# A change to a kernel

A Trainium2 kernel in raw Bass. Each change is traced through the code before it is run; then its result is given, and at the end why.

## The inputs

From the reference program:

~~~python
kernel_name = 'mk_dlrm_tower_d1_rec_r8_e23ac3'
~~~

The reference program's inputs, by name, type and shape:

~~~text
r_dense_features: float32 [512, 128]
ids: int32 [512, 26]
tbl_0: float32 [12500, 128]
tbl_1: float32 [1250, 128]
tbl_2: float32 [12500, 128]
tbl_3: float32 [1250, 128]
tbl_4: float32 [12500, 128]
tbl_5: float32 [12500, 128]
tbl_6: float32 [125000, 128]
tbl_7: float32 [12500, 128]
tbl_8: float32 [12500, 128]
tbl_9: float32 [1000, 128]
tbl_10: float32 [1250, 128]
tbl_11: float32 [1000, 128]
tbl_12: float32 [12500, 128]
tbl_13: float32 [1000, 128]
tbl_14: float32 [12500, 128]
tbl_15: float32 [12500, 128]
tbl_16: float32 [1000, 128]
tbl_17: float32 [1000, 128]
tbl_18: float32 [1250, 128]
tbl_19: float32 [1000, 128]
tbl_20: float32 [1000, 128]
tbl_21: float32 [1000, 128]
tbl_22: float32 [1000, 128]
tbl_23: float32 [1000, 128]
tbl_24: float32 [1000, 128]
tbl_25: float32 [1000, 128]
W_top1: float32 [607, 512]
b_top1: float32 [512]
W_top2: float32 [512, 256]
b_top2: float32 [256]
W_top3: float32 [256, 1]
~~~

## The kernel

This version passes the check below.

~~~python
from contextlib import ExitStack
import numpy as np
import concourse.bass as bass
from concourse import mybir
F32 = mybir.dt.float32
F32R = mybir.dt.float32r
I32 = mybir.dt.int32
I16 = mybir.dt.int16
ALU = mybir.AluOpType
ACT = mybir.ActivationFunctionType
P = 128
BATCH = 512
TABLES = 26
SLOTS = TABLES + 1
D = 128
TILES = BATCH // P
N1, N2 = 512, 256
N1_BLOCKS, N2_BLOCKS = N1 // P, N2 // P
ONEHOT_TABLES = [9, 11, 13, 16, 17, 19, 20, 21, 22, 23, 24, 25]
ONEHOT_ROWS = 1000
CHUNKS_1H = 8
PARTS_1H = ONEHOT_ROWS // CHUNKS_1H
PART_PIECES = [slice(0, PARTS_1H // 16 * 16), slice(PARTS_1H // 16 * 16, PARTS_1H)]
NH = len(ONEHOT_TABLES)
FULL = 7
FIRST_TILE = [0] * FULL + [1] * (NH - FULL)
RAW = 4
IDS_GROUPS = [range(0, 1), range(1, 2), range(2, 4), range(4, 8), range(8, NH)]
IDS_GROUP = [g for g, group in enumerate(IDS_GROUPS) for i in group]
LO_EVERY = CHUNKS_1H // 2
GATHER_TABLES = [t for t in range(TABLES) if t not in ONEHOT_TABLES] + ONEHOT_TABLES[FULL:]
NG = len(GATHER_TABLES)
SLOT_FEATURES = [0] + [t + 1 for t in GATHER_TABLES] + [t + 1 for t in ONEHOT_TABLES[:FULL]]
ONEHOT_SLOT = [SLOT_FEATURES.index(t + 1) for t in ONEHOT_TABLES]
GATHERED = [NG] + [NG - (NH - FULL)] * (TILES - 1)
FIRST_ROW = [sum(GATHERED[:t]) for t in range(TILES)]
def slot_groups(t):
    sizes = [4, 4, 4, 4, 3] if t == 0 else [4, 4, 4, 2] if t < TILES - 1 else [4, 4, 4, 1, 1]
    assert sum(sizes) == GATHERED[t]
    starts = [1 + sum(sizes[:g]) for g in range(len(sizes))]
    return [range(a, a + n) for a, n in zip(starts, sizes)]
GROUPS = [slot_groups(t) for t in range(TILES)]
QUAD = 32
QUADS = P // QUAD
COLUMNS = 2
PAIR = 2
GRAM_FILLS = 4
FILL = QUAD // GRAM_FILLS
ROW = SLOTS * QUAD
COLUMN_ROWS = P // COLUMNS // PAIR
EMB_ORDER = np.arange(BATCH).reshape(TILES, PAIR, COLUMNS, QUAD).transpose(0, 2, 3, 1).reshape(BATCH)
LANES = SLOTS - 1
HALF_LANES = LANES // 2
CHUNKS = 3
STEPS = (SLOTS + 1) // 2
RUNS = STEPS // CHUNKS
PAIR_READS = [(0, LANES, RUNS, 0, CHUNKS, 0, 1),
              (LANES * RUNS, HALF_LANES, 1, 0, 2, 0, STEPS - 1),
              (LANES * RUNS, HALF_LANES, 1, 2, 1, HALF_LANES, STEPS - 1)]
PAIR_PARTS = LANES * RUNS + HALF_LANES
PAIR_LOADS = QUADS + len(PAIR_READS) - 1
def pair_rows():
    place = {}
    for part, lanes, runs, chunk, chunks, i, k in PAIR_READS:
        for lane, run, c in np.ndindex(lanes, runs, chunks):
            place[(chunk + c, part + lane * runs + run)] = \
                divmod((SLOTS + 1) * (i + lane) + k + run * chunks + c, SLOTS)
    rows = [place[(c, p)] for c in range(CHUNKS) for p in range(PAIR_PARTS)]
    assert len({frozenset(r) for r in rows}) == len(rows) == SLOTS * (SLOTS - 1) // 2
    return rows
PAIR_ROWS = pair_rows()
ORDER = [("onehot", 0), ("onehot", 1), ("onehot", 2), ("transpose", 0, 0), ("onehot", 3), ("transpose", 0, 1),
         ("onehot", 4), ("transpose", 0, 2), ("onehot", 5), ("transpose", 0, 3), ("onehot", 6), ("transpose", 0, 4),
         ("onehot", 7), ("gram", 0), ("transpose", 1, 0), ("onehot", 8), ("transpose", 1, 1),
         ("onehot", 9), ("transpose", 1, 2), ("onehot", 10), ("transpose", 1, 3), ("transpose", 2, 0),
         ("onehot", 11), ("transpose", 2, 1), ("gram", 1), ("dense", 0), ("layer1", 0, 0), ("layer1", 0, 1),
         ("transpose", 2, 2), ("transpose", 2, 3),
         ("gram", 2), ("layer2", 0), ("dense", 1), ("layer3", 0), ("transpose", 3, 0),
         ("layer1", 1, 0), ("layer1", 1, 1), ("transpose", 3, 1), ("layer2", 1), ("dense", 2), ("layer3", 1),
         ("transpose", 3, 2), ("transpose", 3, 3), ("transpose", 3, 4),
         ("gram", 3), ("layer1", 2, 0), ("layer1", 2, 1), ("layer2", 2), ("dense", 3), ("layer3", 2),
         ("layer1", 3, 0), ("layer1", 3, 1), ("layer2", 3), ("layer3", 3)]
DENSE_PLACED_AFTER = ("onehot", 4)
UNITS = [s for s in ORDER if s[0] in ("onehot", "transpose")]
UNIT_OF = {s: u for u, s in enumerate(UNITS)}
WARM_UP = 8
def units_before_gram(t):
    n = sum(s in UNIT_OF for s in ORDER[:ORDER.index(("gram", t))])
    assert all(UNIT_OF[s] < n for s in UNITS if (FIRST_TILE[s[1]] if s[0] == "onehot" else s[1]) <= t)
    return n
def bank_turn(step):
    return [s for s in UNITS if s[0] == step[0]].index(step)
def units_before_reuse(step):
    kind = [s for s in UNITS if s[0] == step[0]]
    turn = kind.index(step)
    return UNIT_OF[kind[turn - 2]] + 1 if turn >= 2 else 0
def dlrm_tower(nc, dense, ids, onehot_ids, tables, w_pairs, w_dense, b1, w2, b2, w3, out):
    scratch = nc.dram_tensor("pair_scratch", [TILES * QUADS * COLUMN_ROWS * ROW], F32, kind="Internal").ap()
    with ExitStack() as ctx:
        def sb(name, shape, dt=F32):
            return ctx.enter_context(nc.sbuf_tensor(name, shape, dt))
        def sem(name):
            return ctx.enter_context(nc.semaphore(name))
        emb = sb("emb", [P, BATCH // PAIR, SLOTS, PAIR])
        dense_sb = sb("dense_sb", [P, BATCH])
        rows = sb("rows", [P, sum(GATHERED), D])
        gather_ids = sb("gather_ids", [P, TILES, NG], I32)
        match_ids = sb("match_ids", [P, NH, BATCH], I16)
        table_raw = sb("table_raw", [PARTS_1H, RAW, CHUNKS_1H * D])
        table_hi = sb("table_hi", [PARTS_1H, 2, CHUNKS_1H * D], F32R)
        table_lo = sb("table_lo", [PARTS_1H, 2, CHUNKS_1H * D], F32R)
        onehot = sb("onehot", [PARTS_1H, 2, CHUNKS_1H, BATCH], F32R)
        row_numbers_int = sb("row_numbers_int", [PARTS_1H, CHUNKS_1H], I32)
        row_numbers = sb("row_numbers", [PARTS_1H, CHUNKS_1H])
        act_warm_up = sb("act_warm_up", [PARTS_1H, 1])
        identity = sb("identity", [P, P])
        gram_rows = sb("gram_rows", [P, 2, PAIR, ROW])
        pairs = sb("pairs", [PAIR_PARTS, TILES, QUADS * CHUNKS * QUAD])
        w1_pairs = sb("w1_pairs", [PAIR_PARTS, CHUNKS, N1])
        w1_dense_parts = sb("w1_dense_parts", [P, 2, N1])
        w1_dense = sb("w1_dense", [P, N1])
        w2_sb = sb("w2_sb", [P, N1_BLOCKS, N2])
        w3_sb = sb("w3_sb", [P, N2_BLOCKS])
        b1_sb = sb("b1_sb", [P, N1_BLOCKS])
        b2_sb = sb("b2_sb", [P, N2_BLOCKS])
        hidden1 = sb("hidden1", [P, 2, N1_BLOCKS, P])
        hidden2 = sb("hidden2", [P, 2, N2_BLOCKS, P])
        y_sb = sb("y_sb", [1, BATCH])
        def psum(name):
            return ctx.enter_context(nc.psum_tensor(name, [P, 512], F32))
        onehot_bank = [psum(f"onehot_bank{i}") for i in range(2)]
        transpose_bank = [psum(f"transpose_bank{i}") for i in range(2)]
        gram_bank = [psum(f"gram_bank{i}") for i in range(2)]
        layer1_bank = [psum(f"layer1_bank{i}") for i in range(2)]
        hi_mirror = layer1_bank
        layer2_bank = onehot_bank
        def served(i):
            return slice(FIRST_TILE[i] * P, BATCH)
        def bank_of(step):
            return (onehot_bank if step[0] == "onehot" else transpose_bank)[bank_turn(step) % 2]
        def layer1_psum(n):
            return layer1_bank[n // 2][:, (n % 2) * P:(n % 2 + 1) * P]
        def layer2_psum(m):
            return layer2_bank[m][:, (TILES - 1) * P:]
        def y_psum(t):
            return layer2_bank[t == TILES - 1][0:1, t % (TILES - 1) * P:(t % (TILES - 1) + 1) * P]
        ids_loaded = sem("ids_loaded")
        dense_loaded = sem("dense_loaded")
        dense_placed = sem("dense_placed")
        match_ids_loaded = [sem(f"match_ids_loaded{g}") for g in range(len(IDS_GROUPS))]
        table_loaded = [sem(f"table_loaded{i}") for i in range(NH)]
        second_half_loaded = sem("second_half_loaded")
        dense_weights_loaded = sem("dense_weights_loaded")
        pair_weights_loaded = sem("pair_weights_loaded")
        weights23_loaded = sem("weights23_loaded")
        identity_zeroed = sem("identity_zeroed")
        identity_ready = sem("identity_ready")
        row_numbers_made = sem("row_numbers_made")
        row_numbers_ready = sem("row_numbers_ready")
        gathered = {(t, g): sem(f"gathered{t}_{g}") for t in range(TILES) for g in range(len(GROUPS[t]))}
        hi_ready = sem("hi_ready")
        hi_mirrored = sem("hi_mirrored")
        lo_halves = sem("lo_halves")
        onehot_ready = sem("onehot_ready")
        w1_dense_ready = sem("w1_dense_ready")
        unit_filled = sem("unit_filled")
        unit_copied = sem("unit_copied")
        gram_filled = sem("gram_filled")
        gram_copied_act = sem("gram_copied_act")
        gram_copied_dve = sem("gram_copied_dve")
        place_stored = {(t, j): sem(f"place_stored{t}_{j}") for t in range(TILES) for j in range(PAIR)}
        pool_pairs_loaded = sem("pool_pairs_loaded")
        pairs_loaded = [sem(f"pairs_loaded{t}") for t in range(TILES)]
        layer1_filled = sem("layer1_filled")
        hidden1_act = sem("hidden1_act")
        hidden1_dve = sem("hidden1_dve")
        layer2_filled = sem("layer2_filled")
        hidden2_act = sem("hidden2_act")
        hidden2_dve = sem("hidden2_dve")
        y_filled = sem("y_filled")
        y_copied = sem("y_copied")
        out_stored = sem("out_stored")
        block = ctx.enter_context(nc.Block())
        width = CHUNKS_1H * D
        def table_pieces(i):
            return [slice(0, width // 2), slice(width // 2, width)] if i == 0 else [slice(0, width)]
        def hi_done(i):
            return i + 2
        def copied_by_act(fill):
            return fill < GRAM_FILLS or fill % 2 == 0
        def gram_copied(fill):
            by_act = copied_by_act(fill)
            return (gram_copied_act if by_act else gram_copied_dve,
                    sum(copied_by_act(f) == by_act for f in range(fill + 1)))
        def wait_tile_copied(queue, t):
            queue.wait_ge(*gram_copied(GRAM_FILLS * (t + 1) - 2))
            queue.wait_ge(*gram_copied(GRAM_FILLS * (t + 1) - 1))
        def store_place(queue, t, place):
            size = COLUMNS * COLUMN_ROWS * ROW
            start = (t * PAIR + place) * size
            queue.dma_start(scratch[start:start + size].rearrange("(p x) -> p x", x=ROW),
                            gram_rows[place::PAIR, t % 2, place, :]).then_inc(place_stored[(t, place)], 16)
        def pair_source(t, q, i, k):
            return (t * QUADS + q) * COLUMN_ROWS * ROW + ((SLOTS + 1) * i + k) * QUAD
        def pair_place(t, part, parts, chunk, chunks):
            dst = pairs[part:part + parts, t, :].rearrange("i (q x) -> i q x", q=QUADS)
            return dst[:, :, chunk * QUAD:(chunk + chunks) * QUAD]
        def load_quad(queue, t, q, loaded):
            part, lanes, runs, chunk, chunks, i, k = PAIR_READS[0]
            source = bass.AP(scratch.tensor, pair_source(t, q, i, k),
                             [[(SLOTS + 1) * QUAD, lanes], [chunks * QUAD, runs], [1, chunks * QUAD]])
            queue.dma_start(pair_place(t, part, lanes * runs, chunk, chunks)[:, q, :], source).then_inc(loaded, 16)
        def load_last_step(queue, t, loaded, part, lanes, runs, chunk, chunks, i, k):
            source = bass.AP(scratch.tensor, pair_source(t, 0, i, k),
                             [[(SLOTS + 1) * QUAD, lanes], [COLUMN_ROWS * ROW, QUADS], [1, chunks * QUAD]])
            queue.dma_start(pair_place(t, part, lanes * runs, chunk, chunks), source).then_inc(loaded, 16)
        @block.sync
        def _(sp):
            def load_match_ids(g):
                group = IDS_GROUPS[g]
                part = onehot_ids[:, group[0] * BATCH:(group[-1] + 1) * BATCH]
                sp.dma_start(match_ids[:, group[0]:group[-1] + 1, :], part.to_broadcast([P, len(group) * BATCH])) \
                  .then_inc(match_ids_loaded[g], 16)
            def load_table(i):
                if i >= RAW:
                    sp.wait_ge(lo_halves, 2 * (i - RAW + 1))
                source = tables[ONEHOT_TABLES[i]].rearrange("(p c) d -> p (c d)", c=CHUNKS_1H)
                for half, loaded in zip(table_pieces(i), (table_loaded[i], second_half_loaded)):
                    for parts in PART_PIECES:
                        sp.dma_start(table_raw[parts, i % RAW, half], source[parts, half]).then_inc(loaded, 16)
            sp.dma_start(gather_ids[:, :, :], ids).then_inc(ids_loaded, 16)
            for i in range(NH):
                if i == IDS_GROUPS[IDS_GROUP[i]][0]:
                    load_match_ids(IDS_GROUP[i])
                load_table(i)
                if i == 4:
                    sp.dma_start(dense_sb[:, :], dense).then_inc(dense_loaded, 16)
            sp.dma_start(w1_dense_parts[:, :, :], w_dense).then_inc(dense_weights_loaded, 16)
            sp.dma_start(w1_pairs[:, :, :], w_pairs).then_inc(pair_weights_loaded, 16)
            sp.dma_start(b1_sb[:, :], b1).then_inc(pair_weights_loaded, 16)
            sp.dma_start(w2_sb[:, :, :], w2).then_inc(weights23_loaded, 16)
            sp.dma_start(b2_sb[:, :], b2).then_inc(weights23_loaded, 16)
            sp.dma_start(w3_sb[:, :], w3).then_inc(weights23_loaded, 16)
            for t in range(TILES):
                own = range(PAIR) if t < TILES - 1 else range(1)
                wait_tile_copied(sp, t)
                for place in own:
                    store_place(sp, t, place)
                for place in own:
                    sp.wait_ge(place_stored[(t, place)], 16)
                    for q in range(place * COLUMNS, (place + 1) * COLUMNS):
                        load_quad(sp, t, q, pairs_loaded[t])
                for place in range(len(own), PAIR):
                    sp.wait_ge(place_stored[(t, place)], 16)
                load_last_step(sp, t, pairs_loaded[t], *PAIR_READS[1])
                if t < TILES - 1:
                    load_last_step(sp, t, pairs_loaded[t], *PAIR_READS[2])
            sp.wait_ge(y_copied, 2)
            sp.dma_start(out.rearrange("n one -> one n"), y_sb[:, :]).then_inc(out_stored, 16)
            sp.wait_ge(out_stored, 16)
        @block.gpsimd
        def _(pool):
            nc.gpsimd.iota(row_numbers_int[:, :], pattern=[[1, CHUNKS_1H]], base=0,
                           channel_multiplier=CHUNKS_1H).then_inc(row_numbers_made, 1)
            nc.gpsimd.memset(identity[:, :], 0.0).then_inc(identity_zeroed, 1)
            pool.wait_ge(identity_zeroed, 1)
            nc.gpsimd.affine_select(out=identity[:, :], in_=identity[:, :], compare_op=ALU.not_equal,
                                    fill=1.0, base=0, pattern=[[-1, P]], channel_multiplier=1) \
                     .then_inc(identity_ready, 1)
            pool.wait_ge(ids_loaded, 16)
            for t in range(TILES):
                for g, group in enumerate(GROUPS[t]):
                    for slot in group:
                        pool.indirect_dma_start(
                            rows[:, FIRST_ROW[t] + slot - 1, :], None, tables[GATHER_TABLES[slot - 1]],
                            bass.IndirectOffsetOnAxis(ap=gather_ids[:, t, slot - 1:slot], axis=0),
                        ).then_inc(gathered[(t, g)], 16)
            t = TILES - 1
            wait_tile_copied(pool, t)
            store_place(pool, t, 1)
            pool.wait_ge(place_stored[(t, 1)], 16)
            for q in range(COLUMNS, QUADS):
                load_quad(pool, t, q, pool_pairs_loaded)
            pool.wait_ge(place_stored[(t, 0)], 16)
            load_last_step(pool, t, pool_pairs_loaded, *PAIR_READS[2])
        @block.tensor
        def _(pe):
            def fill_onehot(i):
                step = ("onehot", i)
                bank = bank_of(step)
                if units_before_reuse(step):
                    pe.wait_ge(unit_copied, units_before_reuse(step))
                pe.wait_ge(hi_ready, 1 if i == 0 else hi_done(i))
                for c in range(CHUNKS_1H):
                    if i == 0 and c == CHUNKS_1H // 2:
                        pe.wait_ge(hi_ready, hi_done(0))
                    pe.wait_ge(onehot_ready, i * CHUNKS_1H + c + 1)
                    nc.tensor.matmul(bank[:, served(i)], table_hi[:, i % 2, c * D:(c + 1) * D],
                                     onehot[:, i % 2, c, served(i)], start=(c == 0), stop=False)
                pe.wait_ge(lo_halves, 2 * (i + 1))
                for c in range(CHUNKS_1H):
                    last = nc.tensor.matmul(bank[:, served(i)], table_lo[:, i % 2, c * D:(c + 1) * D],
                                            onehot[:, i % 2, c, served(i)],
                                            start=False, stop=(c == CHUNKS_1H - 1))
                last.then_inc(unit_filled, 1)
            def fill_transpose(t, g):
                step = ("transpose", t, g)
                bank = bank_of(step)
                if units_before_reuse(step):
                    pe.wait_ge(unit_copied, units_before_reuse(step))
                pe.wait_ge(gathered[(t, g)], 16 * len(GROUPS[t][g]))
                for n, slot in enumerate(GROUPS[t][g]):
                    last = nc.tensor.transpose(bank[:, n * P:(n + 1) * P], rows[:, FIRST_ROW[t] + slot - 1, :], identity[:, :])
                last.then_inc(unit_filled, 1)
            def fill_gram(t):
                pe.wait_ge(unit_copied, units_before_gram(t))
                if t == 0:
                    pe.wait_ge(dense_placed, 1)
                for fill in range(GRAM_FILLS * t, GRAM_FILLS * (t + 1)):
                    if fill >= 2:
                        pe.wait_ge(*gram_copied(fill - 2))
                    for n in range(FILL):
                        for column in range(COLUMNS):
                            pair = (t * P + column * P // COLUMNS) // PAIR + (fill % GRAM_FILLS) * FILL + n
                            vectors = emb[:, pair, :, :].rearrange("d b j -> d (b j)")
                            last = nc.tensor.matmul(
                                gram_bank[fill % 2][column * P // COLUMNS:column * P // COLUMNS + PAIR * SLOTS,
                                                    n * PAIR * SLOTS:(n + 1) * PAIR * SLOTS],
                                vectors, vectors, start=True, stop=True)
                    last.then_inc(gram_filled, 1)
            def fill_dense(t):
                if t == 0:
                    pe.wait_ge(w1_dense_ready, 1)
                    pe.wait_ge(dense_loaded, 16)
                for n in range(N1_BLOCKS):
                    if t >= 1 and n % 2 == 0:
                        pe.wait_ge((hidden1_act, hidden1_dve)[n // 2], t)
                    nc.tensor.matmul(layer1_psum(n), w1_dense[:, n * P:(n + 1) * P], dense_sb[:, t * P:(t + 1) * P],
                                     start=(n % 2 == 0), stop=False, skip_group_check=True)
            def fill_layer1(t, half):
                if t == 0:
                    pe.wait_ge(pair_weights_loaded, 32)
                if t < TILES - 1:
                    pe.wait_ge(pairs_loaded[t], 16 * PAIR_LOADS)
                else:
                    pe.wait_ge(pairs_loaded[t], 16 * PAIR_LOADS // 2)
                    pe.wait_ge(pool_pairs_loaded, 16 * PAIR_LOADS // 2)
                moving = pairs[:, t, :].rearrange("i (q c s) -> i c q s", q=QUADS, c=CHUNKS)
                for n in range(2 * half, 2 * half + 2):
                    for c in range(CHUNKS):
                        last = nc.tensor.matmul(layer1_psum(n), w1_pairs[:, c, n * P:(n + 1) * P], moving[:, c],
                                                start=False, stop=(c == CHUNKS - 1), skip_group_check=True)
                last.then_inc(layer1_filled, 1)
            def fill_layer2(t):
                if t == 0:
                    pe.wait_ge(weights23_loaded, 48)
                for half in range(2):
                    pe.wait_ge((hidden1_act, hidden1_dve)[half], t + 1)
                    for m in range(N2_BLOCKS):
                        if t >= 1 and half == 0:
                            pe.wait_ge((hidden2_act, hidden2_dve)[m], t)
                        for n in (2 * half, 2 * half + 1):
                            last = nc.tensor.matmul(layer2_psum(m), w2_sb[:, n, m * P:(m + 1) * P],
                                                    hidden1[:, t % 2, n, :],
                                                    start=(n == 0), stop=(n == N1_BLOCKS - 1))
                        if half == 1:
                            last.then_inc(layer2_filled, 1)
            def fill_layer3(t):
                if t == TILES - 1:
                    pe.wait_ge(hidden2_dve, t + 1)
                for m in range(N2_BLOCKS):
                    pe.wait_ge((hidden2_act, hidden2_dve)[m], t + 1)
                    last = nc.tensor.matmul(y_psum(t), w3_sb[:, m:m + 1], hidden2[:, t % 2, m, :],
                                            start=(m == 0), stop=(m == N2_BLOCKS - 1))
                last.then_inc(y_filled, 1)
            pe.wait_ge(identity_ready, 1)
            for n in range(WARM_UP):
                nc.tensor.matmul(gram_bank[n % 2][:, n // 2 % 4 * P:(n // 2 % 4 + 1) * P], identity[:, :],
                                 identity[:, :], start=True, stop=True)
            for step in ORDER:
                if step[0] == "onehot":
                    fill_onehot(step[1])
                elif step[0] == "transpose":
                    fill_transpose(step[1], step[2])
                elif step[0] == "gram":
                    fill_gram(step[1])
                elif step[0] == "dense":
                    fill_dense(step[1])
                elif step[0] == "layer1":
                    fill_layer1(step[1], step[2])
                elif step[0] == "layer2":
                    fill_layer2(step[1])
                else:
                    fill_layer3(step[1])
        def gram_to_rows(engine, copy, fill):
            t, part = divmod(fill, GRAM_FILLS)
            engine.wait_ge(gram_filled, fill + 1)
            if t >= 2 and part < 2:
                for place in range(PAIR):
                    engine.wait_ge(place_stored[(t - 2, place)], 16)
            rows_of_tile = gram_rows[:, t % 2, :, :].rearrange("p j (b n) -> p j b n", n=QUAD)
            return copy(rows_of_tile[:, :, :, part * FILL:(part + 1) * FILL],
                        gram_bank[fill % 2][:, 0:FILL * PAIR * SLOTS].rearrange("p (n b j) -> p j b n", j=PAIR, b=SLOTS))
        @block.scalar
        def _(act):
            def convert_table(i):
                for half, loaded in zip(table_pieces(i), (table_loaded[i], second_half_loaded)):
                    act.wait_ge(loaded, 16 * len(PART_PIECES))
                    if i >= 2:
                        act.wait_ge(unit_filled, UNIT_OF[("onehot", i - 2)] + 1)
                    nc.scalar.copy(table_hi[:, i % 2, half], table_raw[:, i % RAW, half]).then_inc(hi_ready, 1)
            def mirror(i, half):
                if i >= 1:
                    act.wait_ge(lo_halves, 2 * (i - 1) + half + 1)
                act.wait_ge(hi_ready, hi_done(i))
                nc.scalar.copy(hi_mirror[half][0:PARTS_1H, :],
                               table_hi[:, i % 2, half * width // 2:(half + 1) * width // 2].bitcast(F32)) \
                         .then_inc(hi_mirrored, 1)
            act.wait_ge(row_numbers_ready, 1)
            nc.scalar.activation(act_warm_up[:, :], row_numbers[:, 0:1], ACT.Identity)
            convert_table(0)
            mirror(0, 0)
            mirror(0, 1)
            convert_table(1)
            mirror(1, 0)
            for step in ORDER:
                if step[0] == "onehot":
                    i = step[1]
                    if i + 1 < NH:
                        mirror(i + 1, 1)
                    act.wait_ge(unit_filled, UNIT_OF[step] + 1)
                    if i + 2 < NH:
                        convert_table(i + 2)
                    nc.scalar.copy(emb[:, FIRST_TILE[i] * P // PAIR:, ONEHOT_SLOT[i], :],
                                   bank_of(step)[:, served(i)].rearrange("d (n j) -> d n j", j=PAIR)) \
                             .then_inc(unit_copied, 1)
                    if i + 2 < NH:
                        mirror(i + 2, 0)
                    if step == DENSE_PLACED_AFTER:
                        act.wait_ge(dense_loaded, 16)
                        for place in range(PAIR):
                            last = nc.scalar.copy(
                                emb[:, :, 0, place].rearrange("d (t c n) -> d t c n", t=TILES, n=QUAD),
                                dense_sb[:, :].rearrange("d (t j c n) -> d t j c n", t=TILES, j=PAIR, n=QUAD)[:, :, place])
                        last.then_inc(dense_placed, 1)
                elif step[0] == "transpose":
                    _, t, g = step
                    slots = GROUPS[t][g]
                    act.wait_ge(unit_filled, UNIT_OF[step] + 1)
                    nc.scalar.copy(
                        emb[:, t * P // PAIR:(t + 1) * P // PAIR, slots[0]:slots[-1] + 1, :].rearrange("d s n j -> d n s j"),
                        bank_of(step)[:, 0:len(slots) * P].rearrange("d (n s j) -> d n s j", s=P // PAIR, j=PAIR),
                    ).then_inc(unit_copied, 1)
                elif step[0] == "gram":
                    t = step[1]
                    for fill in range(GRAM_FILLS * t, GRAM_FILLS * (t + 1)):
                        if copied_by_act(fill):
                            gram_to_rows(act, nc.scalar.copy, fill).then_inc(gram_copied_act, 1)
                elif step[0] == "layer1" and step[2] == 0:
                    t = step[1]
                    if t == 0:
                        act.wait_ge(pair_weights_loaded, 32)
                    act.wait_ge(layer1_filled, 2 * t + 1)
                    if t >= 2:
                        act.wait_ge(layer2_filled, 2 * (t - 1))
                    for n in (0, 1):
                        last = nc.scalar.activation(hidden1[:, t % 2, n, :], layer1_psum(n), ACT.Relu,
                                                    bias=b1_sb[:, n:n + 1])
                    last.then_inc(hidden1_act, 1)
                elif step[0] == "layer2":
                    t = step[1]
                    if t == 0:
                        act.wait_ge(weights23_loaded, 48)
                    act.wait_ge(layer2_filled, 2 * t + 1)
                    if t >= 2:
                        act.wait_ge(y_filled, t - 1)
                    nc.scalar.activation(hidden2[:, t % 2, 0, :], layer2_psum(0), ACT.Relu,
                                         bias=b2_sb[:, 0:1]).then_inc(hidden2_act, 1)
        @block.vector
        def _(dve):
            dve.wait_ge(row_numbers_made, 1)
            nc.vector.tensor_copy(row_numbers[:, :], row_numbers_int[:, :]).then_inc(row_numbers_ready, 1)
            dve.wait_ge(row_numbers_ready, 1)
            for i in range(NH):
                dve.wait_ge(match_ids_loaded[IDS_GROUP[i]], 16)
                if i >= 2:
                    dve.wait_ge(unit_filled, UNIT_OF[("onehot", i - 2)] + 1)
                for c in range(CHUNKS_1H):
                    nc.vector.tensor_scalar(onehot[:, i % 2, c, served(i)], match_ids[0:PARTS_1H, i, served(i)],
                                            row_numbers[:, c:c + 1], None, ALU.is_equal).then_inc(onehot_ready, 1)
                    if c % LO_EVERY == LO_EVERY - 1:
                        half = c // LO_EVERY
                        dve.wait_ge(hi_mirrored, 2 * i + half + 1)
                        piece = slice(half * width // 2, (half + 1) * width // 2)
                        nc.vector.tensor_tensor(table_lo[:, i % 2, piece], table_raw[:, i % RAW, piece],
                                                hi_mirror[half][0:PARTS_1H, :], ALU.subtract).then_inc(lo_halves, 1)
                if i == NH - 1:
                    dve.wait_ge(dense_weights_loaded, 16)
                    nc.vector.tensor_tensor(w1_dense[:, :], w1_dense_parts[:, 0, :], w1_dense_parts[:, 1, :],
                                            ALU.add).then_inc(w1_dense_ready, 1)
            for step in ORDER:
                if step[0] == "gram":
                    for fill in range(GRAM_FILLS * step[1], GRAM_FILLS * (step[1] + 1)):
                        if not copied_by_act(fill):
                            gram_to_rows(dve, nc.vector.tensor_copy, fill).then_inc(gram_copied_dve, 1)
                elif step[0] == "layer1" and step[2] == 1:
                    t = step[1]
                    if t == 0:
                        dve.wait_ge(pair_weights_loaded, 32)
                    dve.wait_ge(layer1_filled, 2 * t + 2)
                    if t >= 2:
                        dve.wait_ge(layer2_filled, 2 * (t - 1))
                    for n in (2, 3):
                        last = nc.vector.tensor_scalar(hidden1[:, t % 2, n, :], layer1_psum(n), b1_sb[:, n:n + 1], 0.0,
                                                       ALU.add, ALU.max)
                    last.then_inc(hidden1_dve, 1)
                elif step[0] == "layer2":
                    t = step[1]
                    if t == 0:
                        dve.wait_ge(weights23_loaded, 48)
                    dve.wait_ge(layer2_filled, 2 * t + 2)
                    if t >= 2:
                        dve.wait_ge(y_filled, t - 1)
                    nc.vector.tensor_scalar(hidden2[:, t % 2, 1, :], layer2_psum(1), b2_sb[:, 1:2], 0.0,
                                            ALU.add, ALU.max).then_inc(hidden2_dve, 1)
            dve.wait_ge(hidden2_act, TILES)
            dve.wait_ge(y_filled, TILES - 1)
            nc.vector.tensor_copy(y_sb[:, 0:(TILES - 1) * P], layer2_bank[0][0:1, 0:(TILES - 1) * P]).then_inc(y_copied, 1)
            dve.wait_ge(y_filled, TILES)
            nc.vector.tensor_copy(y_sb[:, (TILES - 1) * P:], y_psum(TILES - 1)).then_inc(y_copied, 1)
def kernel(**inputs):
    import concourse.bacc as bacc
    from concourse.bass_utils import run_bass_kernel_spmd
    pair_of = {p: n for n, p in enumerate(zip(*np.triu_indices(SLOTS, k=1)))}
    w1 = np.asarray(inputs["W_top1"])
    w_rows = [D + pair_of[tuple(sorted((SLOT_FEATURES[a], SLOT_FEATURES[b])))]
              for a, b in PAIR_ROWS]
    ids = np.asarray(inputs["ids"])[EMB_ORDER]
    gather_ids = np.ascontiguousarray(ids[:, GATHER_TABLES])
    arrays = {
        "dense": np.ascontiguousarray(np.asarray(inputs["r_dense_features"]).T),
        "ids": np.ascontiguousarray(gather_ids.reshape(TILES, P, NG).transpose(1, 0, 2)),
        "onehot_ids": np.ascontiguousarray(ids.T[ONEHOT_TABLES].astype(np.int16).reshape(1, -1)),
        "w_pairs": np.ascontiguousarray(w1[w_rows].reshape(CHUNKS, PAIR_PARTS, N1).transpose(1, 0, 2)),
        "w_dense": np.stack([w1[:D], w1[-D:]], axis=1),
        "b1": np.ascontiguousarray(np.asarray(inputs["b_top1"]).reshape(N1_BLOCKS, P).T),
        "w2": np.ascontiguousarray(np.asarray(inputs["W_top2"]).reshape(N1_BLOCKS, P, N2).transpose(1, 0, 2)),
        "b2": np.ascontiguousarray(np.asarray(inputs["b_top2"]).reshape(N2_BLOCKS, P).T),
        "w3": np.ascontiguousarray(np.asarray(inputs["W_top3"]).reshape(N2_BLOCKS, P).T),
    }
    tables = {f"tbl_{n}": np.asarray(inputs[f"tbl_{n}"]) for n in range(TABLES)}
    nc = bacc.Bacc("TRN2", target_bir_lowering=False, num_devices=1)
    def dram(name, a):
        return nc.dram_tensor(name, a.shape, mybir.dt.from_np(a.dtype), kind="ExternalInput").ap()
    given = {name: dram(name, a) for name, a in arrays.items()}
    given["tables"] = [dram(name, a) for name, a in tables.items()]
    given["out"] = nc.dram_tensor("y", (BATCH, 1), F32, kind="ExternalOutput").ap()
    dlrm_tower(nc, **given)
    result = run_bass_kernel_spmd(nc, [{**arrays, **tables}], core_ids=[0])
    return result.results[0]["y"]
~~~

## The check

Each version is built for the chip and then run in the instruction-level simulator with its race detector on. The run must end, and the outputs must be finite and agree with the reference within bounds. A version can fail by a data race, a semaphore race, a deadlock, NaN or inf, wrong values, a read of memory that it has not written, or a refusal by the build. The simulator fills memory that was never written with NaN and refuses most reads of bytes that still belong to an earlier tile.

## Change 1, to the kernel above

~~~diff
--- before.py
+++ after.py
@@ -22,12 +22,12 @@
 PARTS_1H = ONEHOT_ROWS // CHUNKS_1H
 PART_PIECES = [slice(0, PARTS_1H // 16 * 16), slice(PARTS_1H // 16 * 16, PARTS_1H)]
 NH = len(ONEHOT_TABLES)
-FULL = 7
+FULL = 8
 FIRST_TILE = [0] * FULL + [1] * (NH - FULL)
 RAW = 4
 IDS_GROUPS = [range(0, 1), range(1, 2), range(2, 4), range(4, 8), range(8, NH)]
 IDS_GROUP = [g for g, group in enumerate(IDS_GROUPS) for i in group]
-LO_EVERY = CHUNKS_1H // 2
+LO_PIECES = [range(0, 3), range(3, 6), range(6, CHUNKS_1H)]
 GATHER_TABLES = [t for t in range(TABLES) if t not in ONEHOT_TABLES] + ONEHOT_TABLES[FULL:]
 NG = len(GATHER_TABLES)
 SLOT_FEATURES = [0] + [t + 1 for t in GATHER_TABLES] + [t + 1 for t in ONEHOT_TABLES[:FULL]]
@@ -35,7 +35,7 @@
 GATHERED = [NG] + [NG - (NH - FULL)] * (TILES - 1)
 FIRST_ROW = [sum(GATHERED[:t]) for t in range(TILES)]
 def slot_groups(t):
-    sizes = [4, 4, 4, 4, 3] if t == 0 else [4, 4, 4, 2] if t < TILES - 1 else [4, 4, 4, 1, 1]
+    sizes = [4, 4, 4, 4, 2] if t == 0 else [4, 4, 4, 2] if t < TILES - 1 else [4, 4, 4, 1, 1]
     assert sum(sizes) == GATHERED[t]
     starts = [1 + sum(sizes[:g]) for g in range(len(sizes))]
     return [range(a, a + n) for a, n in zip(starts, sizes)]
@@ -71,13 +71,13 @@
 PAIR_ROWS = pair_rows()
 ORDER = [("onehot", 0), ("onehot", 1), ("onehot", 2), ("transpose", 0, 0), ("onehot", 3), ("transpose", 0, 1),
          ("onehot", 4), ("transpose", 0, 2), ("onehot", 5), ("transpose", 0, 3), ("onehot", 6), ("transpose", 0, 4),
-         ("onehot", 7), ("gram", 0), ("transpose", 1, 0), ("onehot", 8), ("transpose", 1, 1),
+         ("onehot", 7), ("transpose", 1, 0), ("gram", 0), ("onehot", 8), ("transpose", 1, 1),
          ("onehot", 9), ("transpose", 1, 2), ("onehot", 10), ("transpose", 1, 3), ("transpose", 2, 0),
          ("onehot", 11), ("transpose", 2, 1), ("gram", 1), ("dense", 0), ("layer1", 0, 0), ("layer1", 0, 1),
-         ("transpose", 2, 2), ("transpose", 2, 3),
-         ("gram", 2), ("layer2", 0), ("dense", 1), ("layer3", 0), ("transpose", 3, 0),
-         ("layer1", 1, 0), ("layer1", 1, 1), ("transpose", 3, 1), ("layer2", 1), ("dense", 2), ("layer3", 1),
-         ("transpose", 3, 2), ("transpose", 3, 3), ("transpose", 3, 4),
+         ("transpose", 2, 2), ("transpose", 2, 3), ("layer2", 0), ("dense", 1),
+         ("gram", 2), ("layer3", 0), ("transpose", 3, 0),
+         ("layer1", 1, 0), ("layer1", 1, 1), ("transpose", 3, 1), ("layer2", 1), ("transpose", 3, 2), ("dense", 2),
+         ("transpose", 3, 3), ("layer3", 1), ("transpose", 3, 4),
          ("gram", 3), ("layer1", 2, 0), ("layer1", 2, 1), ("layer2", 2), ("dense", 3), ("layer3", 2),
          ("layer1", 3, 0), ("layer1", 3, 1), ("layer2", 3), ("layer3", 3)]
 DENSE_PLACED_AFTER = ("onehot", 4)
@@ -85,9 +85,9 @@
 UNIT_OF = {s: u for u, s in enumerate(UNITS)}
 WARM_UP = 8
 def units_before_gram(t):
-    n = sum(s in UNIT_OF for s in ORDER[:ORDER.index(("gram", t))])
-    assert all(UNIT_OF[s] < n for s in UNITS if (FIRST_TILE[s[1]] if s[0] == "onehot" else s[1]) <= t)
-    return n
+    needed = [s for s in UNITS if (FIRST_TILE[s[1]] if s[0] == "onehot" else s[1]) <= t]
+    assert all(ORDER.index(s) < ORDER.index(("gram", t)) for s in needed)
+    return max(UNIT_OF[s] for s in needed) + 1
 def bank_turn(step):
     return [s for s in UNITS if s[0] == step[0]].index(step)
 def units_before_reuse(step):
@@ -131,8 +131,8 @@
         onehot_bank = [psum(f"onehot_bank{i}") for i in range(2)]
         transpose_bank = [psum(f"transpose_bank{i}") for i in range(2)]
         gram_bank = [psum(f"gram_bank{i}") for i in range(2)]
-        layer1_bank = [psum(f"layer1_bank{i}") for i in range(2)]
-        hi_mirror = layer1_bank
+        hi_mirror = ctx.enter_context(nc.psum_tensor("hi_mirror", [P, 2 * 512], F32))
+        layer1_bank = [hi_mirror[:, 0:512], hi_mirror[:, 512:]]
         layer2_bank = onehot_bank
         def served(i):
             return slice(FIRST_TILE[i] * P, BATCH)
@@ -160,7 +160,7 @@
         gathered = {(t, g): sem(f"gathered{t}_{g}") for t in range(TILES) for g in range(len(GROUPS[t]))}
         hi_ready = sem("hi_ready")
         hi_mirrored = sem("hi_mirrored")
-        lo_halves = sem("lo_halves")
+        lo_pieces = sem("lo_pieces")
         onehot_ready = sem("onehot_ready")
         w1_dense_ready = sem("w1_dense_ready")
         unit_filled = sem("unit_filled")
@@ -186,15 +186,25 @@
             return [slice(0, width // 2), slice(width // 2, width)] if i == 0 else [slice(0, width)]
         def hi_done(i):
             return i + 2
+        LAST_FILL = TILES * GRAM_FILLS - 1
         def copied_by_act(fill):
-            return fill < GRAM_FILLS or fill % 2 == 0
+            return fill < GRAM_FILLS or fill % 2 == 0 or fill == LAST_FILL
+        def copied_by_dve(fill):
+            return not copied_by_act(fill) or fill == LAST_FILL
+        def act_copies(fill):
+            return sum(copied_by_act(f) for f in range(fill + 1))
+        def dve_copies(fill):
+            return sum(copied_by_dve(f) for f in range(fill + 1))
         def gram_copied(fill):
-            by_act = copied_by_act(fill)
-            return (gram_copied_act if by_act else gram_copied_dve,
-                    sum(copied_by_act(f) == by_act for f in range(fill + 1)))
-        def wait_tile_copied(queue, t):
-            queue.wait_ge(*gram_copied(GRAM_FILLS * (t + 1) - 2))
-            queue.wait_ge(*gram_copied(GRAM_FILLS * (t + 1) - 1))
+            return (gram_copied_act, act_copies(fill)) if copied_by_act(fill) else (gram_copied_dve, dve_copies(fill))
+        def wait_place_copied(queue, t, place):
+            last = GRAM_FILLS * (t + 1) - 1
+            if last == LAST_FILL:
+                queue.wait_ge(gram_copied_act, act_copies(last if place == 0 else last - 1))
+                queue.wait_ge(gram_copied_dve, dve_copies(last if place == 1 else last - 1))
+            else:
+                queue.wait_ge(*gram_copied(last - 1))
+                queue.wait_ge(*gram_copied(last))
         def store_place(queue, t, place):
             size = COLUMNS * COLUMN_ROWS * ROW
             start = (t * PAIR + place) * size
@@ -223,7 +233,7 @@
                   .then_inc(match_ids_loaded[g], 16)
             def load_table(i):
                 if i >= RAW:
-                    sp.wait_ge(lo_halves, 2 * (i - RAW + 1))
+                    sp.wait_ge(lo_pieces, len(LO_PIECES) * (i - RAW + 1))
                 source = tables[ONEHOT_TABLES[i]].rearrange("(p c) d -> p (c d)", c=CHUNKS_1H)
                 for half, loaded in zip(table_pieces(i), (table_loaded[i], second_half_loaded)):
                     for parts in PART_PIECES:
@@ -243,8 +253,8 @@
             sp.dma_start(w3_sb[:, :], w3).then_inc(weights23_loaded, 16)
             for t in range(TILES):
                 own = range(PAIR) if t < TILES - 1 else range(1)
-                wait_tile_copied(sp, t)
                 for place in own:
+                    wait_place_copied(sp, t, place)
                     store_place(sp, t, place)
                 for place in own:
                     sp.wait_ge(place_stored[(t, place)], 16)
@@ -276,7 +286,7 @@
                             bass.IndirectOffsetOnAxis(ap=gather_ids[:, t, slot - 1:slot], axis=0),
                         ).then_inc(gathered[(t, g)], 16)
             t = TILES - 1
-            wait_tile_copied(pool, t)
+            wait_place_copied(pool, t, 1)
             store_place(pool, t, 1)
             pool.wait_ge(place_stored[(t, 1)], 16)
             for q in range(COLUMNS, QUADS):
@@ -297,7 +307,7 @@
                     pe.wait_ge(onehot_ready, i * CHUNKS_1H + c + 1)
                     nc.tensor.matmul(bank[:, served(i)], table_hi[:, i % 2, c * D:(c + 1) * D],
                                      onehot[:, i % 2, c, served(i)], start=(c == 0), stop=False)
-                pe.wait_ge(lo_halves, 2 * (i + 1))
+                pe.wait_ge(lo_pieces, len(LO_PIECES) * (i + 1))
                 for c in range(CHUNKS_1H):
                     last = nc.tensor.matmul(bank[:, served(i)], table_lo[:, i % 2, c * D:(c + 1) * D],
                                             onehot[:, i % 2, c, served(i)],
@@ -392,35 +402,36 @@
                     fill_layer2(step[1])
                 else:
                     fill_layer3(step[1])
-        def gram_to_rows(engine, copy, fill):
+        def gram_to_rows(engine, copy, fill, places=slice(0, PAIR)):
             t, part = divmod(fill, GRAM_FILLS)
             engine.wait_ge(gram_filled, fill + 1)
             if t >= 2 and part < 2:
                 for place in range(PAIR):
                     engine.wait_ge(place_stored[(t - 2, place)], 16)
             rows_of_tile = gram_rows[:, t % 2, :, :].rearrange("p j (b n) -> p j b n", n=QUAD)
-            return copy(rows_of_tile[:, :, :, part * FILL:(part + 1) * FILL],
-                        gram_bank[fill % 2][:, 0:FILL * PAIR * SLOTS].rearrange("p (n b j) -> p j b n", j=PAIR, b=SLOTS))
+            grams = gram_bank[fill % 2][:, 0:FILL * PAIR * SLOTS].rearrange("p (n b j) -> p j b n", j=PAIR, b=SLOTS)
+            return copy(rows_of_tile[:, places, :, part * FILL:(part + 1) * FILL], grams[:, places])
         @block.scalar
         def _(act):
+            def convert_piece(i, half, loaded):
+                act.wait_ge(loaded, 16 * len(PART_PIECES))
+                if i >= 2:
+                    act.wait_ge(unit_filled, UNIT_OF[("onehot", i - 2)] + 1)
+                nc.scalar.copy(table_hi[:, i % 2, half], table_raw[:, i % RAW, half]).then_inc(hi_ready, 1)
             def convert_table(i):
-                for half, loaded in zip(table_pieces(i), (table_loaded[i], second_half_loaded)):
-                    act.wait_ge(loaded, 16 * len(PART_PIECES))
-                    if i >= 2:
-                        act.wait_ge(unit_filled, UNIT_OF[("onehot", i - 2)] + 1)
-                    nc.scalar.copy(table_hi[:, i % 2, half], table_raw[:, i % RAW, half]).then_inc(hi_ready, 1)
+                convert_piece(i, slice(0, width), table_loaded[i])
             def mirror(i, half):
                 if i >= 1:
-                    act.wait_ge(lo_halves, 2 * (i - 1) + half + 1)
-                act.wait_ge(hi_ready, hi_done(i))
-                nc.scalar.copy(hi_mirror[half][0:PARTS_1H, :],
+                    act.wait_ge(lo_pieces, len(LO_PIECES) * (i - 1) + half + 2)
+                act.wait_ge(hi_ready, half + 1 if i == 0 else hi_done(i))
+                nc.scalar.copy(hi_mirror[0:PARTS_1H, half * width // 2:(half + 1) * width // 2],
                                table_hi[:, i % 2, half * width // 2:(half + 1) * width // 2].bitcast(F32)) \
                          .then_inc(hi_mirrored, 1)
             act.wait_ge(row_numbers_ready, 1)
             nc.scalar.activation(act_warm_up[:, :], row_numbers[:, 0:1], ACT.Identity)
-            convert_table(0)
-            mirror(0, 0)
-            mirror(0, 1)
+            for half, loaded in enumerate((table_loaded[0], second_half_loaded)):
+                convert_piece(0, table_pieces(0)[half], loaded)
+                mirror(0, half)
             convert_table(1)
             mirror(1, 0)
             for step in ORDER:
@@ -429,11 +440,13 @@
                     if i + 1 < NH:
                         mirror(i + 1, 1)
                     act.wait_ge(unit_filled, UNIT_OF[step] + 1)
-                    if i + 2 < NH:
+                    if i + 2 < NH and i != FULL - 1:
                         convert_table(i + 2)
                     nc.scalar.copy(emb[:, FIRST_TILE[i] * P // PAIR:, ONEHOT_SLOT[i], :],
                                    bank_of(step)[:, served(i)].rearrange("d (n j) -> d n j", j=PAIR)) \
                              .then_inc(unit_copied, 1)
+                    if i + 2 < NH and i == FULL - 1:
+                        convert_table(i + 2)
                     if i + 2 < NH:
                         mirror(i + 2, 0)
                     if step == DENSE_PLACED_AFTER:
@@ -455,7 +468,8 @@
                     t = step[1]
                     for fill in range(GRAM_FILLS * t, GRAM_FILLS * (t + 1)):
                         if copied_by_act(fill):
-                            gram_to_rows(act, nc.scalar.copy, fill).then_inc(gram_copied_act, 1)
+                            places = slice(0, 1) if fill == LAST_FILL else slice(0, PAIR)
+                            gram_to_rows(act, nc.scalar.copy, fill, places).then_inc(gram_copied_act, 1)
                 elif step[0] == "layer1" and step[2] == 0:
                     t = step[1]
                     if t == 0:
@@ -485,15 +499,14 @@
                 dve.wait_ge(match_ids_loaded[IDS_GROUP[i]], 16)
                 if i >= 2:
                     dve.wait_ge(unit_filled, UNIT_OF[("onehot", i - 2)] + 1)
-                for c in range(CHUNKS_1H):
-                    nc.vector.tensor_scalar(onehot[:, i % 2, c, served(i)], match_ids[0:PARTS_1H, i, served(i)],
-                                            row_numbers[:, c:c + 1], None, ALU.is_equal).then_inc(onehot_ready, 1)
-                    if c % LO_EVERY == LO_EVERY - 1:
-                        half = c // LO_EVERY
-                        dve.wait_ge(hi_mirrored, 2 * i + half + 1)
-                        piece = slice(half * width // 2, (half + 1) * width // 2)
-                        nc.vector.tensor_tensor(table_lo[:, i % 2, piece], table_raw[:, i % RAW, piece],
-                                                hi_mirror[half][0:PARTS_1H, :], ALU.subtract).then_inc(lo_halves, 1)
+                for n, chunks in enumerate(LO_PIECES):
+                    for c in chunks:
+                        nc.vector.tensor_scalar(onehot[:, i % 2, c, served(i)], match_ids[0:PARTS_1H, i, served(i)],
+                                                row_numbers[:, c:c + 1], None, ALU.is_equal).then_inc(onehot_ready, 1)
+                    dve.wait_ge(hi_mirrored, 2 * i + (1 if n == 0 else 2))
+                    piece = slice(chunks[0] * D, (chunks[-1] + 1) * D)
+                    nc.vector.tensor_tensor(table_lo[:, i % 2, piece], table_raw[:, i % RAW, piece],
+                                            hi_mirror[0:PARTS_1H, piece], ALU.subtract).then_inc(lo_pieces, 1)
                 if i == NH - 1:
                     dve.wait_ge(dense_weights_loaded, 16)
                     nc.vector.tensor_tensor(w1_dense[:, :], w1_dense_parts[:, 0, :], w1_dense_parts[:, 1, :],
@@ -501,8 +514,9 @@
             for step in ORDER:
                 if step[0] == "gram":
                     for fill in range(GRAM_FILLS * step[1], GRAM_FILLS * (step[1] + 1)):
-                        if not copied_by_act(fill):
-                            gram_to_rows(dve, nc.vector.tensor_copy, fill).then_inc(gram_copied_dve, 1)
+                        if copied_by_dve(fill):
+                            places = slice(1, PAIR) if fill == LAST_FILL else slice(0, PAIR)
+                            gram_to_rows(dve, nc.vector.tensor_copy, fill, places).then_inc(gram_copied_dve, 1)
                 elif step[0] == "layer1" and step[2] == 1:
                     t = step[1]
                     if t == 0:
~~~

### Trace

1. Hunks in order.
 - `FULL = 8`: `FIRST_TILE`, `GATHER_TABLES`, `rows` and `gather_ids` shapes, slot numbers.
 - `LO_PIECES` replaces `LO_EVERY`; tile 0 group sizes end in 2.
 - `ORDER` moves `transpose 1,0`, `layer2 0`, `dense 1`, `transpose 3,2`, `layer3 1`.
 - `units_before_gram` waits only through the last needed unit.
 - `hi_mirror` is one `[P, 1024]` PSUM tensor; `layer1_bank` is views of it.
 - `lo_halves` becomes `lo_pieces`, three per table.
 - Fill 15 is copied by both ACT and DVE; `wait_place_copied` replaces `wait_tile_copied`.
 - `gram_to_rows` takes `places`; `convert_piece` is interleaved with `mirror` for table 0; `convert_table(9)` moves behind a copy; the DVE loop runs by piece.

2. Shapes. `NH - FULL` = 4, so `NG` = 14 + 4 = 18 and `GATHERED` = [18, 14, 14, 14]. Sizes sum to 18 for tile 0, 4+4+4+2 = 14 for tiles 1 and 2, and 4+4+4+1+1 = 14 for tile 3. All assertions hold. Slots 15..18 are gathered for tile 0 only and filled from one-hot tables 8..11 for later tiles; slots 19..26 come from tables 0..7. The host uses the same `SLOT_FEATURES`. `rows` shrinks from 61 to 60 rows. PSUM is 2+2+2 banks plus one two-bank tensor, 8 in all.

3. Are the units still covered? `UNITS` puts `onehot 7` at 12, `transpose 1,0` at 13, `onehot 11` at 21, `transpose 2,1` at 22, `transpose 2,3` at 24. Gram 0 waits 13, gram 1 waits 22, gram 2 waits 25. The unwaited copy of unit 13 writes emb pairs 64..127, while gram 0 reads pairs 0..63. Unit 22 writes tile 2, while gram 1 reads tile 1. `layer2_bank` reuses the one-hot banks; unit 21 was waited for at gram 1, so both banks are drained. Disjoint in every case.

4. Table 0 start: piece 0 raises `hi_ready` to 1, and `mirror(0,0)` waits 1. Piece 1 raises it to 2, and `mirror(0,1)` waits 2. `convert_table(1)` raises it to 3 = `hi_done(1)`. The raw second half is covered because that conversion waits on `second_half_loaded`.

5. DVE pieces are columns 0..383, 384..767 and 768..1023. Piece 0 waits `hi_mirrored` 2i+1, the other two 2i+2. Piece 1 crosses the bank boundary at 512. Could ACT write under it? `mirror(i,0)` waits `lo_pieces` 3(i-1)+2, so pieces 0 and 1 of the previous table are finished; only piece 2, in bank 1, may be running while ACT writes bank 0. `mirror(i,1)` waits 3(i-1)+3, so bank 1 is free. While ACT writes bank 1 for table i, DVE can only be at piece 0, bank 0. First trip: `mirror(1,0)` waits 2. Middle, i = 5: 14 and 15. Last, i = 11: 35 and 36. PE waits 3(i+1) and SP 3(i-3), both completed tables.

6. Can that chain lock? `mirror(i+1,0)` needs piece 1 of table i, which needs `mirror(i,1)`, earlier on ACT. DVE for table i needs `onehot i-2` filled, which needs only earlier pieces. At i = 7, `convert_table(9)` follows the emb copy but precedes `mirror(9,0)`, so PE's wait for `hi_ready` 11 is met. No cycle.

7. New order. PE `layer2 0` needs both hidden1 halves, produced at the `layer1 0` steps before it. ACT and DVE then take layer2 0 and gram 2. PE `transpose 3,3` needs `transpose 3,1` copied, which ACT does before its `layer2 1`. `layer3 1` needs `hidden2` at 2, produced by ACT and DVE at `layer2 1`. `dense 2` waits hidden1 at 2, from `layer1 1`. Each producer stands earlier.

8. Counts for the last gram: ACT copies fills 12, 14 and 15; DVE copies 13 and 15. SP for place 0 waits `act_copies(15)` and `dve_copies(14)`, covering 12, 13, 14 and its half of 15. The Pool queue for place 1 waits `dve_copies(15)` and `act_copies(14)`. The SBUF writes are `[:, 0:1]` and `[:, 1:2]` of the place dimension, disjoint. Operand shapes agree at [P, 1, 27, 8]. PE asks `gram_copied` only up to fill 13, so the doubled fill confuses no count.

9. What of the PSUM side of fill 15? Both engines read `gram_bank[fill % 2]` = `gram_bank[1]`, all 128 partitions, even columns on ACT and odd ones on DVE. Both run `engine.wait_ge(gram_filled, fill + 1)`, 16. Is there an order between them? ACT's preceding item is fill 14 in bank 0; DVE's is fill 13 in bank 1. Their other waits are on `place_stored` and only for `part < 2`. Neither waits on `gram_copied_act` or `gram_copied_dve`. The one increment releases both, and the two copies of 27 x 8 elements per partition can overlap in one bank and every quadrant.

10. Do two reads matter? The Trainium skill, in "PSUM — Partial Sum Buffer", states that a ScalarE read together with a VectorE read on one bank and quadrant raises `PSUM_COLLISION`, with disjoint columns too, and that the readers mostly get wrong data. The printed code respects this elsewhere: before reading y from bank 0, DVE waits `hidden2_act` at TILES, although its own `layer2_filled` 8 already put the PE writes behind it. That wait separates two reads. Earlier gram fills give each bank one reader, and PE's wait on fill-2 keeps readers of successive fills apart. The pair at fill 15 lacks such a line.

11. Weighing. Mirror pieces, counters, orders and shapes all close. The one open access is the simultaneous ACT and DVE reading of `gram_bank[1]` at fill 15, which nothing orders and which one semaphore value starts together. The forecast is a PSUM bank conflict reported between those two copies. The remaining doubt is whether the check counts a pair of reads.

Verdict before the run: it fails with a data race (chance of passing: 35 in 100).

### Result

The version failed with a data race.

~~~text
PsumBankConflict: PSUM bank conflict (core 0): Activation READ(gram_bank1) and the earlier DVE READ(gram_bank1) both use PSUM bank 5, partitions 0-31, and nothing orders them: the earlier instruction is DVE instruction #146 and engine Activation is only synchronized with DVE instructions through #145.
Prior Instruction I-1649 : DVE TensorCopy wait:S[gram_filled]>=16 out=[dt.float32@gram_rows_set+2616:[[3456, 128], [32, 27], [1, 8]]] in=[dt.float32@gram_bank1_set+1:[[512, 128], [2, 27], [54, 8]]]  update:S[gram_copied_dve]++1
Current Instruction I-1410 : ACT TensorCopy wait:S[gram_filled]>=16 out=[dt.float32@gram_rows_set+1752:[[3456, 128], [32, 27], [1, 8]]] in=[dt.float32@gram_bank1_set:[[512, 128], [2, 27], [54, 8]]]  update:S[gram_copied_act]++1
~~~

## Trying a fix

Step 9 found it: Activation I-1410 and DVE I-1649 both read gram_bank1 (bank 5) after gram_filled 16. At fill 15 only, DVE must wait for gram_copied_act 11, `act_copies(15)`. Other fills have one reader, and the split copy stays.

~~~diff
--- before.py
+++ after.py
@@ -517,4 +517,6 @@
                         if copied_by_dve(fill):
                             places = slice(1, PAIR) if fill == LAST_FILL else slice(0, PAIR)
+                            if fill == LAST_FILL:
+                                dve.wait_ge(gram_copied_act, act_copies(fill))
                             gram_to_rows(dve, nc.vector.tensor_copy, fill, places).then_inc(gram_copied_dve, 1)
                 elif step[0] == "layer1" and step[2] == 1:
~~~

ACT raises `gram_copied_act` to 11 only when its fill 15 copy completes: four copies for tile 0, fills 4 to 14 even, then 15. DVE's read therefore comes after it. No cycle arises, since fill 15 on PE needs DVE only through fill 13, which precedes the new wait, and ACT waits for nothing from DVE's fill 15. The store counts stay as they were. The remaining risk is a second fault hidden in the reordered steps or mirror pieces. Chance of passing: 90 in 100.

The patched version passed the check.

The run confirms that one DVE wait clears the report; the patched version was not run on a chip. The patch cures the fault. It gives up the overlap of the two half copies, but keeps the split, so SP can still store place 0 first. "ACT waits for nothing from DVE's fill 15" holds up to ACT's own copy; its later wait for `layer1_filled` 7 depends on that fill through the Pool loads.

## Why change 1 failed

The message and "PSUM — Partial Sum Buffer" give the rule: two engines on one bank × quadrant must be ordered, two reads included. Before the change `copied_by_act` gave each fill to one engine, so no bank held two readers of a fill. A chip could meet the same fault: that page measured `PSUM_COLLISION` and mostly wrong data for overlapping ACT and DVE reads. The kernel itself was not run on a chip.

The trace in hindsight. The forecast was right, and by the real cause. Step 9 decided it, and step 10 supplied the rule for two reads.

One step is false in a number. Step 5: "Last, i = 11: 35 and 36". The code gives 3 × (11 − 1) + 0 + 2 = 32 and 33. Its conclusion on the mirror holds with those values.

The result settles the doubt in step 11: the check does count a pair of reads. The patched version keeps the single mirror tensor with the three `lo_pieces` per table, the new `ORDER`, the narrower `units_before_gram` and the place counts of the last gram, so its pass supports the conclusions of steps 3 to 8 in the simulator, though no run tested any of them alone. The trace named no second fault, and none showed.

To carry over. When a change lets two engines use one PSUM bank, as here where ScalarE and VectorE share its evacuation, look for an order between their accesses wherever they touch the same 32-partition quadrant; disjoint columns and a shared wait on the matmul do not order two reads of one bank and quadrant.
